# A change to a kernel

A Trainium2 kernel in Tile for eight cores. Each change is traced through the code before it is run; then its result is given, and at the end why.

## The inputs

From the reference program:

~~~python
kernel_name = 'mk_adaln_d1_jaxref_r8_88c12a'
_drawn_inputs = setup_float32
def setup_float32(seed: int=0):
    np.random.seed(seed)
    _w = jnp.asarray
    def _L0_attn_setup():
        import math
        import jax, jax.numpy as jnp
        import numpy as np
        B, T, D = (2, 256, 256)
        NH, NKV = (32, 8)
        HD = D // NH
        key = jax.random.key(0)
        kx, kq, kk, kv, ko = jax.random.split(key, 5)
        s = 1.0 / math.sqrt(D)
        return {'x': jax.random.normal(kx, (B, T, D), dtype=jnp.float32), 'wq': jax.random.normal(kq, (D, NH * HD), dtype=jnp.float32) * s, 'wk': jax.random.normal(kk, (D, NKV * HD), dtype=jnp.float32) * s, 'wv': jax.random.normal(kv, (D, NKV * HD), dtype=jnp.float32) * s, 'wo': jax.random.normal(ko, (NH * HD, D), dtype=jnp.float32) * s}
    _L0_attn_in = _L0_attn_setup()
    def _L0_ffn_setup():
        import jax, jax.numpy as jnp
        import numpy as np
        TOP_K = 4
        key = jax.random.key(0)
        ks = jax.random.split(key, 8)
        B, S, D, E, H, HS = (2, 256, 256, 16, 128, 512)
        scaled = lambda k, shape, fan: jax.random.normal(k, shape, jnp.float32) * fan ** (-0.5)
        return {'x': jax.random.normal(ks[0], (B, S, D), jnp.float32), 'w_router': scaled(ks[1], (D, E), D), 'we1': scaled(ks[2], (E, D, H), D), 'we3': scaled(ks[3], (E, D, H), D), 'we2': scaled(ks[4], (E, H, D), H), 'ws1': scaled(ks[5], (D, HS), D), 'ws3': scaled(ks[6], (D, HS), D), 'ws2': scaled(ks[7], (HS, D), HS)}
    _L0_ffn_in = _L0_ffn_setup()
    _L0_c = _w((lambda *s: np.random.randn(*s).astype(np.float32) * 0.05)(2, 256))
    _L0_wmod = _w((lambda *s: np.random.randn(*s).astype(np.float32) * 0.05)(256, 6 * 256) * 256 ** (-0.5))
    _d = {'L0_attn_x': _L0_attn_in['x'], 'L0_attn_wq': _L0_attn_in['wq'], 'L0_attn_wk': _L0_attn_in['wk'], 'L0_attn_wv': _L0_attn_in['wv'], 'L0_attn_wo': _L0_attn_in['wo'], 'L0_ffn_w_router': _L0_ffn_in['w_router'], 'L0_ffn_we1': _L0_ffn_in['we1'], 'L0_ffn_we3': _L0_ffn_in['we3'], 'L0_ffn_we2': _L0_ffn_in['we2'], 'L0_ffn_ws1': _L0_ffn_in['ws1'], 'L0_ffn_ws3': _L0_ffn_in['ws3'], 'L0_ffn_ws2': _L0_ffn_in['ws2'], 'L0_c': _L0_c, 'L0_wmod': _L0_wmod}
    _x0 = _d['L0_attn_x']
    _d['L0_attn_x'] = jax.random.normal(jax.random.fold_in(jax.random.key(0), 1), (2, 1024, 256), dtype=_x0.dtype)
    del _x0
    return _d
def setup_float32(seed=0):
    import zlib
    import numpy as np
    out = dict(_drawn_inputs(seed))
    spreads = {}
    factors = {}
    for name, (base, spread) in spreads.items():
        noise = np.random.default_rng([zlib.crc32(name.encode()), seed]).standard_normal(out[name].shape)
        drawn = base * np.exp(spread * noise) if base else spread * noise
        out[name] = jnp.asarray(drawn.astype(out[name].dtype))
    for name, factor in factors.items():
        out[name] = (out[name] * factor).astype(out[name].dtype)
    return out
def setup_inputs():
    return {k: jnp.asarray(v).astype(jnp.bfloat16) for k, v in setup_float32(0).items()}
~~~

## The kernel

This version passes the check below.

~~~python
import concourse.bass as bass
from concourse import mybir
from concourse.libnrt import (
    PhysicalAddress,
    get_dma_mask_from_physical,
    logical_to_physical_core_id,
)
BF = mybir.dt.bfloat16
F32 = mybir.dt.float32
ACT = mybir.ActivationFunctionType
ALU = mybir.AluOpType
AX = mybir.AxisListType
ENG = mybir.EngineType
ALL8 = ("core_a", "core_b", "hbm")
QUAD = ("core_b", "hbm")
EPS = 1e-5
def input_shard_spec():
    return {
        "L0_attn_x": ("core_a", None, None),
        "L0_c": ("core_a", None),
        "L0_attn_wq": (None, QUAD),
        "L0_attn_wk": (None, QUAD),
        "L0_attn_wv": (None, QUAD),
    }
def core_plan(arm):
    me = arm.logical
    base = me - me % 8
    phys = [
        logical_to_physical_core_id(base + r, arm.node_id_4, trn_type="TRN2")
        for r in range(8)
    ]
    masks = [get_dma_mask_from_physical(phys[me % 8], p) for p in phys]
    return me % 8, phys, masks
def pick(mask, n, taken=0):
    free = [e for e in range(16) if (mask & ~taken) >> e & 1]
    assert len(free) >= n
    return sum(1 << e for e in free[:n])
CHUNKS = [[(0, 1), (2, 3)], [(4, 5)], [(6, 7)]]
def kernel(tc, ins, outs):
    nc = tc.nc
    x_d = ins["L0_attn_x"]
    out_d = outs[0]
    V, S, G, T, SY = nc.vector, nc.scalar, nc.gpsimd, nc.tensor, nc.sync
    n_of = [sum(32 * len(g) for g in c) for c in CHUNKS]
    where = {}
    for ci, c in enumerate(CHUNKS):
        off = 0
        for g in c:
            for qi in g:
                where[qi] = (ci, g, off)
            off += 32 * len(g)
    pid = SY.partition_id()
    rq = pid % 4
    with (
        tc.sbuf_pool(name="const", bufs=1) as cp,
        tc.sbuf_pool(name="work", bufs=2) as wp,
        tc.psum_pool(name="ps_s", bufs=2) as ps_s,
        tc.psum_pool(name="ps_o", bufs=1) as ps_o,
        tc.psum_pool(name="ps_m", bufs=3) as ps_m,
    ):
        yall = [cp.tile([n, 4, 64], BF, name=f"yall{i}") for i, n in enumerate(n_of)]
        gath = [cp.tile([n, 8, 256], BF, name=f"gath{i}") for i, n in enumerate(n_of)]
        def mt(shape, dt, name):
            return ps_m.tile(shape, dt, name=name, tag="m")
        xsb = cp.tile([128, 8, 256], BF, name="xsb")
        xt = x_d[0].rearrange("(t p) d -> p t d", p=128)
        ccol = cp.tile([128, 2], BF, name="ccol")
        wqr = cp.tile([128, 2, 64], BF, name="wqr")
        wkr = cp.tile([128, 2, 16], BF, name="wkr")
        wv = cp.tile([128, 2, 16], BF, name="wv")
        wmod = cp.tile([128, 2, 1536], BF, name="wmod")
        wmv = ins["L0_wmod"].rearrange("(p k) c -> p k c", k=2)
        warm = cp.tile([1, 2], F32, name="warm")
        SY.dma_start(out=xsb[:, 0:1, :], in_=xt[:, 0:1, :])
        S.dma_start(out=ccol[:], in_=ins["L0_c"].rearrange("o (p k) -> (o p) k", k=2))
        S.dma_start(out=wqr[:], in_=ins["L0_attn_wq"].rearrange("(p k) c -> p k c", k=2))
        SY.dma_start(out=wmod[:, :, 0:512], in_=wmv[:, :, 0:512])
        SY.dma_start(out=wkr[:], in_=ins["L0_attn_wk"].rearrange("(p k) c -> p k c", k=2))
        SY.dma_start(out=xsb[:, 1:2, :], in_=xt[:, 1:2, :])
        SY.dma_start(out=wv[:], in_=ins["L0_attn_wv"].rearrange("(p k) c -> p k c", k=2))
        SY.dma_start(out=xsb[:, 2:4, :], in_=xt[:, 2:4, :])
        SY.dma_start(out=xsb[:, 4:8, :], in_=xt[:, 4:8, :])
        wo = cp.tile([128, 2, 256], BF, name="wo")
        wr = cp.tile([128, 2, 2, 16], BF, name="wr")
        w1 = cp.tile([128, 16, 2, 128], BF, name="w1")
        w3 = cp.tile([128, 16, 2, 128], BF, name="w3")
        w2 = cp.tile([128, 16, 256], BF, name="w2")
        s1 = cp.tile([128, 2, 512], BF, name="s1")
        s3 = cp.tile([128, 2, 512], BF, name="s3")
        s2 = cp.tile([128, 4, 256], BF, name="s2")
        SY.dma_start(out=wmod[:, :, 512:1536], in_=wmv[:, :, 512:1536])
        SY.dma_start(out=wo[:], in_=ins["L0_attn_wo"].rearrange("(p k) c -> p k c", k=2))
        for h in range(2):
            SY.dma_start(out=wr[:, :, h, :], in_=ins["L0_ffn_w_router"].rearrange("(p k) c -> p k c", k=2))
        SY.dma_start(out=s1[:], in_=ins["L0_ffn_ws1"].rearrange("(p k) c -> p k c", k=2))
        SY.dma_start(out=s3[:], in_=ins["L0_ffn_ws3"].rearrange("(p k) c -> p k c", k=2))
        xres = []
        for ci, c in enumerate(CHUNKS):
            t = cp.tile([n_of[ci], 256], BF, name=f"xres{ci}")
            off = 0
            for g in c:
                L = 32 * len(g)
                xv = x_d[0, 128 * g[0] : 128 * g[0] + 4 * L, :].rearrange("(r i) d -> r i d", r=4)
                SY.dma_start(out=t[off : off + L, :], in_=xv[bass.ds(rq, 1), :, :].rearrange("o i d -> (o i) d"))
                off += L
            xres.append(t)
        SY.dma_start(out=w1[:], in_=ins["L0_ffn_we1"].rearrange("e (p k) h -> p e k h", k=2))
        SY.dma_start(out=w3[:], in_=ins["L0_ffn_we3"].rearrange("e (p k) h -> p e k h", k=2))
        SY.dma_start(out=s2[:], in_=ins["L0_ffn_ws2"].rearrange("(e p) d -> p e d", p=128))
        SY.dma_start(out=w2[:], in_=ins["L0_ffn_we2"].rearrange("e p d -> p e d"))
        identf = cp.tile([128, 128], F32, name="identf")
        ident = cp.tile([128, 128], BF, name="ident")
        mhalf = cp.tile([128, 2], F32, name="mhalf")
        V.memset(mhalf[:], -0.5)
        wqp = cp.tile([128, 2, 2, 128], BF, name="wqp")
        wkp = cp.tile([128, 2, 128], BF, name="wkp")
        V.memset(wqp[:], 0.0)
        V.memset(wkp[:], 0.0)
        vaug = cp.tile([128, 8, 2, 32], BF, name="vaug")
        V.memset(vaug[:], 0.0)
        V.memset(vaug[:, :, :, 8:9], 1.0)
        G.memset(identf[:], 1.0)
        G.affine_select(out=identf[:], in_=identf[:], pattern=[[-1, 128]], compare_op=ALU.is_equal, fill=0.0, base=0, channel_multiplier=1)
        V.tensor_copy(ident[:], identf[:])
        onecol = cp.tile([128, 1], F32, name="onecol")
        iv = identf[:].rearrange("p (c z) -> p z c", z=32)
        V.reduce_sum(onecol[:], iv[:, 8, :], axis=AX.X)
        fold = cp.tile([128, 2, 9], BF, name="fold")
        iw = ident[:].rearrange("p (t g z) -> p t g z", g=2, z=32)
        for t in range(2):
            for kk in range(2):
                qd = wqp[:, kk, :, 64 * t : 64 * t + 64].rearrange("p j (g z) -> p j g z", z=32)
                qs = wqr[:, kk, :].rearrange("p (g t j d) -> p t j g d", g=2, t=2, j=2)[:, t]
                V.tensor_copy(qd[:, :, :, 0:8], qs)
                V.tensor_scalar_mul(qd[:, :, :, 16:24], qs, -1.0)
            kv = wkp[:, :, 64 * t : 64 * t + 64].rearrange("p k (g z) -> p k g z", z=32)
            ks = wkr[:].rearrange("p k (g d) -> p k g d", g=2)
            V.tensor_copy(kv[:, :, :, 0:8], ks)
            V.tensor_scalar_mul(kv[:, :, :, 16:24], ks, -1.0)
        th_c = cp.tile([128, 2], F32, name="th_c")
        sc = cp.tile([128, 2], F32, name="sc")
        sch = cp.tile([128, 2], F32, name="sch")
        sc_hi = cp.tile([128, 2], BF, name="sc_hi")
        sc_lo = cp.tile([128, 2], BF, name="sc_lo")
        S.activation(th_c[:], ccol[:], ACT.Tanh, scale=0.5)
        V.scalar_tensor_tensor(sc[:], th_c[:], 1.0, ccol[:], op0=ALU.add, op1=ALU.mult)
        V.tensor_scalar_mul(sch[:], sc[:], 0.5)
        V.tensor_copy(sc_hi[:], sch[:])
        def vecs(secs, name):
            mvp = mt([128, 4], F32, "mvp")
            for m, sec in enumerate(secs):
                wsec = wmod[:, :, 256 * sec : 256 * sec + 256].rearrange("p k (c l) -> p k l c", l=2)
                for l in range(2):
                    for k in range(2):
                        T.matmul(mvp[:, 2 * m + l : 2 * m + l + 1], lhsT=wsec[:, k, l, :], rhs=sc_hi[:, k : k + 1], start=(k == 0), stop=(k == 1))
            mv = cp.tile([128, 4], F32, name=name)
            V.tensor_copy(mv[:, 0:2], mvp[:, 0:2])
            V.tensor_scalar_add(mv[:, 2:4], mvp[:, 2:4], 1.0)
            return mv
        schb = cp.tile([128, 2, 2, 128], BF, name="schb")
        def gate(sec, name):
            gp = mt([128, 256], F32, "gp")
            n = 0
            for part in range(2):
                for k in range(2):
                    T.matmul(gp[:], lhsT=schb[:, part, k, :], rhs=wmod[:, k, 256 * sec : 256 * sec + 256], start=(n == 0), stop=(n == 3))
                    n += 1
            mag = wp.tile([128, 256], F32, name="mag")
            sg = wp.tile([128, 256], F32, name="sg")
            o = cp.tile([128, 256], F32, name=name)
            S.activation(mag[:], gp[:], ACT.Abs, scale=2.0)
            V.tensor_scalar(sg[:], gp[:], 0.0, 0.5, op0=ALU.is_ge, op1=ALU.subtract)
            V.scalar_tensor_tensor(o[:], mag[:], 0.5, sg[:], op0=ALU.max, op1=ALU.mult)
            return o
        qt = cp.tile([128, 2, 1024], BF, name="qt")
        kt = cp.tile([128, 1024], BF, name="kt")
        blocks = [(0,), (1,), (2, 3), (4, 5), (6, 7)]
        stq = cp.tile([128, 5], F32, name="stq")
        stk = cp.tile([128, 5], F32, name="stk")
        def pre(bi):
            tiles = blocks[bi]
            L = len(tiles)
            t0, n = tiles[0], 128 * L
            tok = slice(128 * t0, 128 * t0 + n)
            mvs = wp.tile([128, 2, 2], F32, name="mvs")
            for i, t in enumerate(tiles):
                st = wp.tile([128, 6], F32, name="st")
                V.bn_stats(st[:], xsb[:, t, :])
                V.bn_aggr(mvs[:, i, :], st[:])
            ve = wp.tile([128, 2], F32, name="ve")
            rstd = wp.tile([128, 2], F32, name="rstd")
            V.tensor_scalar_add(ve[:, :L], mvs[:, :L, 1], EPS)
            G.tensor_tensor(rstd[:, :L], ve[:, :L], mhalf[:, :L], op=ALU.pow)
            xn = wp.tile([128, 2, 256], BF, name="xn")
            for i, t in enumerate(tiles):
                V.tensor_scalar(xn[:, i, :], xsb[:, t, :], mvs[:, i, 0:1], rstd[:, i : i + 1], op0=ALU.subtract, op1=ALU.mult)
            yield
            hp = mt([128, 2, 256], BF, "hp")
            for i in range(L):
                xv = xn[:, i, :].rearrange("p (c k) -> p k c", k=2)
                for k in range(2):
                    T.transpose(hp[:, k, 128 * i : 128 * i + 128], xv[:, k, :], ident[:])
            ht = wp.tile([128, 2, 256], BF, name="ht")
            for k in range(2):
                if bi < 2 and k == 0:
                    S.activation(ht[:, k, :n], hp[:, k, :n], ACT.Identity, bias=mva[:, k : k + 1], scale=mva[:, 2 + k : 3 + k])
                else:
                    V.tensor_scalar(ht[:, k, :n], hp[:, k, :n], mva[:, 2 + k : 3 + k], mva[:, k : k + 1], op0=ALU.mult, op1=ALU.add)
            yield
            kp = mt([128, 256], F32, "kp")
            for k in range(2):
                T.matmul(kp[:, :n], lhsT=wkp[:, k, :], rhs=ht[:, k, :n], start=(k == 0), stop=(k == 1))
            V.tensor_scalar(kt[:, tok], kp[:, :n], onecol[:], -1.0e30, op0=ALU.add, op1=ALU.max, accum_out=stk[:, bi : bi + 1])
            qp = mt([128, 2, 256], F32, "qp")
            for j in range(2):
                for k in range(2):
                    T.matmul(qp[:, j, :n], lhsT=wqp[:, k, j, :], rhs=ht[:, k, :n], start=(k == 0), stop=(k == 1))
            V.tensor_scalar(qt[:, :, tok], qp[:, :, :n], 0.0, -1.0e30, op0=ALU.add, op1=ALU.max, accum_out=stq[:, bi : bi + 1])
            vp = mt([128, 2, 2, 8], F32, "vp")
            for i in range(L):
                for k in range(2):
                    T.matmul(vp[:, i, :, :], lhsT=ht[:, k, 128 * i : 128 * i + 128], rhs=wv[:, k, :], start=(k == 0), stop=(k == 1))
            V.tensor_copy(vaug[:, t0 : t0 + L, :, 0:8], vp[:, :L])
            yield
        scale = 0.5 * 8.0 ** -0.5
        def scores(qi, cs, t):
            n = len(cs)
            sp = ps_s.tile([128, 2, 512], F32, name="sp")
            for i, c in enumerate(cs):
                for g in range(2):
                    r = 32 * (2 * t + g)
                    T.matmul(
                        sp[:, g, 256 * i : 256 * i + 256].rearrange("p (j q) -> p j q", j=2), lhsT=kt[r : r + 32, 128 * c : 128 * c + 128],
                        rhs=qt[r : r + 32, :, 128 * qi : 128 * qi + 128], start=True, stop=True)
            p = wp.tile([128, 2, 512], BF, name="p", bufs=8)
            S.activation(p[:, :, : 256 * n], sp[:, :, : 256 * n], ACT.Exp, scale=scale)
            if cs[-1] == qi:
                for g in range(2):
                    pv = p[:, g, 256 * n - 256 : 256 * n].rearrange("p (j q) -> p j q", q=128)
                    G.affine_select(out=pv, in_=pv, pattern=[[0, 2], [1, 128]], compare_op=ALU.is_ge, fill=0.0, base=0, channel_multiplier=-1)
            return p
        def values(op, qi, cs, t, p):
            for i, c in enumerate(cs):
                for g in range(2):
                    o = 32 * (2 * (c % 2) + g)
                    T.matmul(
                        op[o : o + 32, 256 * t : 256 * t + 256], lhsT=vaug[:, c, g, :], rhs=p[:, g, 256 * i : 256 * i + 256],
                        start=(c < 2 and t == 0), stop=(c + 2 > qi and t == 1), skip_group_check=True)
        ybuf = {}
        def finish_q(op, qi):
            rows = 128 if qi else 64
            osb = wp.tile([128, 512], BF, name="osb")
            V.tensor_copy(osb[:rows, :], op[:rows, :])
            return osb, rows
        def make_y(osb, rows, qi):
            tp = mt([128, 4, 2, 9], F32, "tp")
            for j in range(4):
                T.matmul(tp[:, j, :, :], lhsT=osb[:rows, 128 * j : 128 * j + 128], rhs=fold[:rows, :, :], start=True, stop=True)
            ci, grp, off = where[qi]
            i = grp.index(qi)
            if i == 0:
                ybuf[grp] = wp.tile([128, 2, 64], BF, name="y")
            y = ybuf[grp]
            rec = wp.tile([128, 4, 2, 1], F32, name="rec")
            V.reciprocal(rec[:], tp[:, :, :, 8:9])
            yv = y[:, i, :].rearrange("p (g j d) -> p j g d", g=2, j=4)
            for g in range(2):
                V.tensor_tensor(yv[:, :, g, :], tp[:, :, g, 0:8], rec[:, :, g, :].broadcast_to([128, 4, 8]), op=ALU.mult)
            return i == len(grp) - 1
        def send_y(cc, sem, grp):
            ci, _, off = where[grp[0]]
            y = ybuf[grp]
            L = 32 * len(grp)
            for arm in tc.SwitchCoreId([ENG.Pool], n=256):
                rank, phys, masks = core_plan(arm)
                b4, s = rank - rank % 4, rank % 4
                taken, trs = 0, []
                for r in range(4):
                    m = pick(masks[b4 + r], 4, taken)
                    taken |= m
                    pa = PhysicalAddress.from_phys(phys[b4 + r])
                    lo = L * r % 128
                    trs.append(bass.RemoteDMATransfer(
                        dma_engine_mask=m,
                        srcs=[y[lo : lo + L, L * r // 128, :]],
                        dsts=[bass.Dst(yall[ci][off : off + L, s, :], rid=pa.rid, pnc=pa.pnc, write_sem=sem.sem)],
                    ))
                cc.remote_dma_fused(trs)
        folds = {}
        def ffn(cc, ci):
            n = n_of[ci]
            W = 128 // n
            yield
            yield
            cc.wait_inc(ysem[ci], 16 * len(CHUNKS[ci]), acquire=[yall[ci][:]])
            yield
            ytp = mt([128, 2, n], BF, "ytp")
            yv = yall[ci][:].rearrange("p s e -> p (s e)").rearrange("p (c k) -> p k c", k=2)
            for k in range(2):
                T.transpose(ytp[:, k, :], yv[:, k, :], ident[:n, :n])
            yt = wp.tile([128, 2, n], BF, name="yt")
            V.tensor_copy(yt[:], ytp[:])
            yield
            ap = mt([n, 256], F32, "ap")
            for k in range(2):
                T.matmul(ap[:], lhsT=yt[:, k, :], rhs=wo[:, k, :], start=(k == 0), stop=(k == 1))
            x1 = wp.tile([n, 256], F32, name="x1")
            V.tensor_tensor(x1[:], ap[:], ga[:n, :], op=ALU.mult)
            V.tensor_tensor(x1[:], x1[:], xres[ci][:], op=ALU.add)
            st = wp.tile([n, 6], F32, name="st2")
            mv2 = wp.tile([n, 2], F32, name="mv2")
            V.bn_stats(st[:], x1[:])
            V.bn_aggr(mv2[:], st[:])
            ve = wp.tile([n, 1], F32, name="ve2")
            rstd = wp.tile([n, 1], F32, name="rstd2")
            V.tensor_scalar_add(ve[:], mv2[:, 1:2], EPS)
            G.tensor_tensor(rstd[:], ve[:], mhalf[:n, 0:1], op=ALU.pow)
            yield
            yield
            xn = wp.tile([n, 256], BF, name="xn2")
            V.tensor_scalar(xn[:], x1[:], mv2[:, 0:1], rstd[:], op0=ALU.subtract, op1=ALU.mult)
            yield
            hp = mt([128, 2, n], BF, "hp2")
            xv = xn[:].rearrange("p (c k) -> p k c", k=2)
            for k in range(2):
                T.transpose(hp[:, k, :], xv[:, k, :], ident[:n, :n])
            ht = wp.tile([128, 2, n], BF, name="ht2")
            for k in range(2):
                V.tensor_scalar(ht[:, k, :], hp[:, k, :], mvb[:, 2 + k : 3 + k], mvb[:, k : k + 1], op0=ALU.mult, op1=ALU.add)
            yield
            lp = mt([128, 16], F32, "lp")
            wrv = wr[:].rearrange("p k h e -> p k (h e)")
            for w in range(W):
                for k in range(2):
                    T.matmul(lp[w * n : w * n + n, :], lhsT=ht[:, k, :], rhs=wrv[:, k, w * 16 // W : w * 16 // W + 16], start=(k == 0), stop=(k == 1), skip_group_check=True)
            cw = wp.tile([128, 16], F32, name="cw")
            def router():
                lg = wp.tile([128, 16], F32, name="lg")
                V.tensor_copy(lg[:], lp[:])
                m8 = wp.tile([128, 8], F32, name="m8")
                V.max(m8[:], lg[:])
                nm = wp.tile([128, 1], F32, name="nm")
                V.tensor_scalar_mul(nm[:], m8[:, 0:1], -1.0)
                ex = wp.tile([128, 16], F32, name="ex")
                S.activation(ex[:], lg[:], ACT.Exp, bias=nm[:])
                em = wp.tile([128, 16], F32, name="em")
                sm = wp.tile([128, 1], F32, name="sm")
                V.scalar_tensor_tensor(em[:], lg[:], m8[:, 3:4], ex[:], op0=ALU.is_ge, op1=ALU.mult, accum_out=sm[:])
                rs = wp.tile([128, 1], F32, name="rs")
                V.reciprocal(rs[:], sm[:])
                V.tensor_scalar(cw[:], em[:], rs[:], 0.4, op0=ALU.mult, op1=ALU.mult)
            ne, ns = 16 // W, 4 // W
            order = list(range(ne, ne + ns)) + list(range(ne))
            groups = [order[i : i + 2] for i in range(0, ne + ns, 2)]
            if W == 4:
                groups = [[ne], [0, 1], [2, 3]]
            gt = wp.tile([128, ne + ns, 128], BF, name="gt")
            last = ci == len(CHUNKS) - 1
            def products(slots):
                ab = mt([128, 2, 256], F32, "ab")
                for x, (we, ws) in enumerate(((w1, s1), (w3, s3))):
                    for k in range(2):
                        for w in range(W):
                            m = len(slots)
                            if slots[0] >= ne:
                                c0 = 128 * (ns * w + slots[0] - ne)
                                rhs = ws[:, k, c0 : c0 + 128 * m]
                                o = ab[w * n : w * n + n, x, : 128 * m]
                            else:
                                e0 = w * ne + slots[0]
                                rhs = we[:, e0 : e0 + m, k, :]
                                o = ab[w * n : w * n + n, x, : 128 * m].rearrange("p (e h) -> p e h", h=128)
                            T.matmul(o, lhsT=ht[:, k, :], rhs=rhs, start=(k == 0), stop=(k == 1), skip_group_check=True)
                return ab
            def gated(slots, ab, gg, at):
                wd = 128 * len(slots)
                th = wp.tile([128, 256], F32, name="th", bufs=3)
                S.activation(th[:, :wd], ab[:, 0, :wd], ACT.Tanh, scale=0.5)
                u = wp.tile([128, 256], F32, name="u", bufs=3)
                V.scalar_tensor_tensor(u[:, :wd], th[:, :wd], 1.0, ab[:, 0, :wd], op0=ALU.add, op1=ALU.mult)
                if slots[0] >= ne:
                    V.scalar_tensor_tensor(gg[:, at : at + wd], u[:, :wd], 0.1, ab[:, 1, :wd], op0=ALU.mult, op1=ALU.mult)
                else:
                    for i, sl in enumerate(slots):
                        c = slice(128 * i, 128 * i + 128)
                        V.scalar_tensor_tensor(gg[:, at + 128 * i : at + 128 * i + 128], u[:, c], cw[:, sl : sl + 1], ab[:, 1, c], op0=ALU.mult, op1=ALU.mult)
            def turn(slots, gg):
                gp = mt([128, 4, 128], BF, "gp2")
                for i in range(len(slots)):
                    T.transpose(gp[:, i, :], gg[:, 128 * i : 128 * i + 128], ident[:])
                i = 0
                while i < len(slots):
                    m = 1
                    while i + m < len(slots) and slots[i + m] == slots[i] + m:
                        m += 1
                    if last:
                        S.copy(gt[:, slots[i] : slots[i] + m, :], gp[:, i : i + m, :])
                    else:
                        V.tensor_copy(gt[:, slots[i] : slots[i] + m, :], gp[:, i : i + m, :])
                    i += m
            prev = None
            done, gg, turns = [], None, []
            for gi in range(len(groups) + 1):
                if gi < len(groups):
                    ab = products(groups[gi])
                    if gi == 0:
                        router()
                if prev:
                    if gg is None:
                        gg = wp.tile([128, 512], BF, name="gg")
                    gated(*prev, gg, 128 * len(done))
                    done += prev[0]
                if turns:
                    yield
                    turn(*turns.pop())
                if len(done) >= 3 or gi == len(groups):
                    turns.append((done, gg))
                    done, gg = [], None
                prev = (groups[gi], ab) if gi < len(groups) else None
                yield
            turn(*turns.pop())
            yield
            acc = mt([128, 256], F32, "moe")
            for i, sl in enumerate(order):
                for w in range(W):
                    rw = w2[:, w * ne + sl, :] if sl < ne else s2[:, w * ns + sl - ne, :]
                    T.matmul(acc[w * n : w * n + n, :], lhsT=gt[:, sl, w * n : w * n + n], rhs=rw, start=(i == 0), stop=(i == ne + ns - 1), skip_group_check=True)
                if i % 4 == 3 and i < ne + ns - 1:
                    yield
            xo = wp.tile([n, 256], BF, name="xo")
            if W == 1:
                t2 = wp.tile([128, 256], F32, name="t2f")
                V.tensor_tensor(t2[:], acc[:], gb[:], op=ALU.mult)
                V.tensor_tensor(xo[:], t2[:], x1[:], op=ALU.add)
            else:
                t2 = wp.tile([128, 256], BF, name="t2")
                V.tensor_tensor(t2[:], acc[:], gb[:], op=ALU.mult)
                if W not in folds:
                    f = cp.tile([128, n], BF, name=f"fold{W}")
                    V.tensor_tensor(f[:], ident[:, 0:n], ident[:, n : 2 * n], op=ALU.add)
                    for w in range(2, W):
                        V.tensor_tensor(f[:], f[:], ident[:, w * n : w * n + n], op=ALU.add)
                    folds[W] = f
                fp = mt([n, 256], F32, "fp")
                T.matmul(fp[:], lhsT=folds[W][:], rhs=t2[:], start=True, stop=True)
                V.tensor_tensor(xo[:], fp[:], x1[:], op=ALU.add)
            send_out(cc, osem[ci], ci, xo)
            store(cc, osem[ci], ci)
        def send_out(cc, sem, ci, xo):
            for arm in tc.SwitchCoreId([ENG.Pool], n=256):
                rank, phys, masks = core_plan(arm)
                pa = PhysicalAddress.from_phys(phys[0])
                cc.remote_dma_fused([bass.RemoteDMATransfer(
                    dma_engine_mask=pick(masks[0], 8),
                    srcs=[xo[:]],
                    dsts=[bass.Dst(gath[ci][:, rank, :], rid=pa.rid, pnc=pa.pnc, write_sem=sem.sem)],
                )])
        def store(cc, sem, ci):
            for arm in tc.SwitchCoreId([ENG.Pool, ENG.SP], n=256):
                rank, phys, masks = core_plan(arm)
                if rank == 0:
                    cc.wait_inc(sem, 64, acquire=[gath[ci][:]])
                    off = 0
                    for g in CHUNKS[ci]:
                        L = 32 * len(g)
                        for b in range(2):
                            ov = out_d[b, 128 * g[0] : 128 * g[0] + 4 * L, :].rearrange("(s i) d -> i s d", s=4)
                            SY.dma_start(out=ov, in_=gath[ci][off : off + L, 4 * b : 4 * b + 4, :])
                        off += L
        with tc.collective(
            replica_groups=[list(range(8))],
            shared_outs=[t[:] for t in yall + gath],
            sems=2 * len(CHUNKS),
        ) as cc:
            ysem, osem = cc.sems[: len(CHUNKS)], cc.sems[len(CHUNKS) :]
            with tc.manual_schedule(engines={ENG.PE, ENG.Activation}):
                pres = [pre(bi) for bi in range(len(blocks))]
                next(pres[0])
                mva = vecs((0, 1), "mva")
                next(pres[0])
                next(pres[1])
                next(pres[0])
                V.tensor_tensor(fold[:], iw[:, 0, :, 0:9], iw[:, 1, :, 0:9], op=ALU.add)
                next(pres[1])
                def prep():
                    nonlocal ga, gb, mvb
                    next(pres[1])
                    next(pres[2])
                    yield
                    for bi in range(2, len(blocks)):
                        next(pres[bi])
                        if bi + 1 < len(blocks):
                            next(pres[bi + 1])
                        yield
                        next(pres[bi])
                        if bi == 2:
                            V.tensor_copy(schb[:, 0, :, :], sc_hi[:].unsqueeze(2).broadcast_to([128, 2, 128]))
                            V.tensor_tensor(sc_lo[:], sch[:], sc_hi[:], op=ALU.subtract)
                            V.tensor_copy(schb[:, 1, :, :], sc_lo[:].unsqueeze(2).broadcast_to([128, 2, 128]))
                        yield
                    ga = gate(2, "ga")
                    yield
                    mvb = vecs((3, 4), "mvb")
                    yield
                    gb = gate(5, "gb")
                ga = gb = mvb = None
                bg = [prep()]
                units = []
                for qi in range(8):
                    for c in range(0, qi + 1, 2):
                        for t in range(2):
                            units.append((qi, tuple(range(c, min(c + 2, qi + 1))), t))
                ops = {}
                pend, todo = [], []
                def flush():
                    qi, cs, _, _ = pend[0]
                    if cs[0] == 0:
                        ops[qi] = ps_o.tile([128, 512], F32, name="op")
                    for t in range(2):
                        values(ops[qi], *pend.pop(0))
                    if cs[-1] == qi:
                        todo.append((qi, finish_q(ops[qi], qi)))
                def after():
                    while todo:
                        qi, (osb, rows) = todo.pop(0)
                        if make_y(osb, rows, qi):
                            ci, grp, off = where[qi]
                            send_y(cc, ysem[ci], grp)
                            if grp == CHUNKS[ci][-1]:
                                bg.append(ffn(cc, ci))
                def background():
                    for b in bg[:2]:
                        if next(b, "end") == "end":
                            bg.remove(b)
                for un, (qi, cs, t) in enumerate(units):
                    p = scores(qi, cs, t)
                    after()
                    if len(pend) >= 3:
                        flush()
                    pend.append((qi, cs, t, p))
                    background()
                while pend:
                    flush()
                    after()
                while bg:
                    background()
~~~

## The check

Each version is built for the chip and then run in the instruction-level simulator with its race detector on. The run must end, and the outputs must be finite and agree with the reference within bounds. A version can fail by a data race, a semaphore race, a deadlock, NaN or inf, wrong values, a read of memory that it has not written, or a refusal by the build. The simulator fills memory that was never written with NaN and refuses most reads of bytes that still belong to an earlier tile. Tile gives a tile its slot at its first write; tiles of one tag take their slots in the order in which the code first writes them, while other ready work may be reordered; a deadlock over slots is found when the kernel is built. The race detector takes semaphore waits and drains, with what follows from them, as order. Queue order serves between TensorE's matmuls and transposes, except in the row-tile case below; on another engine it does not order a compute instruction's write after an earlier compute instruction's read, whatever the distance. It also counts as data races, when nothing orders them, two engines on one PSUM bank and 32-partition quadrant, reads included; two matmuls from different row tiles of one tiling mode into one bank and quadrant; and two Pool instructions in which different Q7 cores both read or both write the same 16 partitions, the cores being counted from each operand's start partition. A wait on an engine's compute instruction covers its earlier compute instructions. Most reads of SBUF or PSUM bytes last written under another tensor's name are refused, padding included.

## Change 1, to the kernel above

~~~diff
--- before.py
+++ after.py
@@ -122,21 +122,20 @@
         G.memset(identf[:], 1.0)
         G.affine_select(out=identf[:], in_=identf[:], pattern=[[-1, 128]], compare_op=ALU.is_equal, fill=0.0, base=0, channel_multiplier=1)
         V.tensor_copy(ident[:], identf[:])
-        onecol = cp.tile([128, 1], F32, name="onecol")
-        iv = identf[:].rearrange("p (c z) -> p z c", z=32)
-        V.reduce_sum(onecol[:], iv[:, 8, :], axis=AX.X)
         fold = cp.tile([128, 2, 9], BF, name="fold")
         iw = ident[:].rearrange("p (t g z) -> p t g z", g=2, z=32)
         for t in range(2):
-            for kk in range(2):
-                qd = wqp[:, kk, :, 64 * t : 64 * t + 64].rearrange("p j (g z) -> p j g z", z=32)
-                qs = wqr[:, kk, :].rearrange("p (g t j d) -> p t j g d", g=2, t=2, j=2)[:, t]
-                V.tensor_copy(qd[:, :, :, 0:8], qs)
-                V.tensor_scalar_mul(qd[:, :, :, 16:24], qs, -1.0)
-            kv = wkp[:, :, 64 * t : 64 * t + 64].rearrange("p k (g z) -> p k g z", z=32)
-            ks = wkr[:].rearrange("p k (g d) -> p k g d", g=2)
-            V.tensor_copy(kv[:, :, :, 0:8], ks)
-            V.tensor_scalar_mul(kv[:, :, :, 16:24], ks, -1.0)
+            for sg, z0 in ((1.0, 0), (-1.0, 16)):
+                for kk in range(2):
+                    qd = wqp[:, kk].rearrange("p j (g t z) -> p t j g z", g=2, t=2)[:, t, :, :, z0 : z0 + 8]
+                    qs = wqr[:, kk, :].rearrange("p (g t j d) -> p t j g d", g=2, t=2, j=2)[:, t]
+                    V.tensor_scalar_mul(qd, qs, sg)
+                kd = wkp[:].rearrange("p k (g t z) -> p t k g z", g=2, t=2)[:, t, :, :, z0 : z0 + 8]
+                V.tensor_scalar_mul(kd, wkr[:].rearrange("p k (g d) -> p k g d", g=2), sg)
+        msk = cp.tile([128, 2], F32, name="msk")
+        iz = identf[:].rearrange("p (g t z) -> p t g z", g=2, t=2)
+        for t in range(2):
+            V.reduce_sum(msk[:, t : t + 1], iz[:, t], axis=AX.XY)
         th_c = cp.tile([128, 2], F32, name="th_c")
         sc = cp.tile([128, 2], F32, name="sc")
         sch = cp.tile([128, 2], F32, name="sch")
@@ -173,7 +172,7 @@
             V.scalar_tensor_tensor(o[:], mag[:], 0.5, sg[:], op0=ALU.max, op1=ALU.mult)
             return o
         qt = cp.tile([128, 2, 1024], BF, name="qt")
-        kt = cp.tile([128, 1024], BF, name="kt")
+        kt = cp.tile([128, 2, 1024], BF, name="kt")
         blocks = [(0,), (1,), (2, 3), (4, 5), (6, 7)]
         stq = cp.tile([128, 5], F32, name="stq")
         stk = cp.tile([128, 5], F32, name="stk")
@@ -210,7 +209,8 @@
             kp = mt([128, 256], F32, "kp")
             for k in range(2):
                 T.matmul(kp[:, :n], lhsT=wkp[:, k, :], rhs=ht[:, k, :n], start=(k == 0), stop=(k == 1))
-            V.tensor_scalar(kt[:, tok], kp[:, :n], onecol[:], -1.0e30, op0=ALU.add, op1=ALU.max, accum_out=stk[:, bi : bi + 1])
+            S.activation(kt[:, 1, tok], kp[:, :n], ACT.Copy, scale=msk[:, 1:2])
+            V.tensor_scalar(kt[:, 0, tok], kp[:, :n], msk[:, 0:1], -1.0e30, op0=ALU.mult, op1=ALU.max, accum_out=stk[:, bi : bi + 1])
             qp = mt([128, 2, 256], F32, "qp")
             for j in range(2):
                 for k in range(2):
@@ -223,29 +223,25 @@
             V.tensor_copy(vaug[:, t0 : t0 + L, :, 0:8], vp[:, :L])
             yield
         scale = 0.5 * 8.0 ** -0.5
-        def scores(qi, cs, t):
-            n = len(cs)
+        def scores(qi, c):
             sp = ps_s.tile([128, 2, 512], F32, name="sp")
-            for i, c in enumerate(cs):
+            for t in range(2):
                 for g in range(2):
-                    r = 32 * (2 * t + g)
                     T.matmul(
-                        sp[:, g, 256 * i : 256 * i + 256].rearrange("p (j q) -> p j q", j=2), lhsT=kt[r : r + 32, 128 * c : 128 * c + 128],
-                        rhs=qt[r : r + 32, :, 128 * qi : 128 * qi + 128], start=True, stop=True)
-            p = wp.tile([128, 2, 512], BF, name="p", bufs=8)
-            S.activation(p[:, :, : 256 * n], sp[:, :, : 256 * n], ACT.Exp, scale=scale)
-            if cs[-1] == qi:
-                for g in range(2):
-                    pv = p[:, g, 256 * n - 256 : 256 * n].rearrange("p (j q) -> p j q", q=128)
-                    G.affine_select(out=pv, in_=pv, pattern=[[0, 2], [1, 128]], compare_op=ALU.is_ge, fill=0.0, base=0, channel_multiplier=-1)
+                        sp[:, g, 256 * t : 256 * t + 256].rearrange("p (j q) -> p j q", j=2), lhsT=kt[64 * g : 64 * g + 64, t, 128 * c : 128 * c + 128],
+                        rhs=qt[64 * g : 64 * g + 64, :, 128 * qi : 128 * qi + 128], start=True, stop=True)
+            p = wp.tile([128, 2, 512], BF, name="p", bufs=6)
+            S.activation(p[:], sp[:], ACT.Exp, scale=scale)
+            if c == qi:
+                pv = p[:].rearrange("p g (j q) -> p (g j) q", q=128)
+                G.affine_select(out=pv, in_=pv, pattern=[[0, 8], [1, 128]], compare_op=ALU.is_ge, fill=0.0, base=0, channel_multiplier=-1)
             return p
-        def values(op, qi, cs, t, p):
-            for i, c in enumerate(cs):
-                for g in range(2):
-                    o = 32 * (2 * (c % 2) + g)
-                    T.matmul(
-                        op[o : o + 32, 256 * t : 256 * t + 256], lhsT=vaug[:, c, g, :], rhs=p[:, g, 256 * i : 256 * i + 256],
-                        start=(c < 2 and t == 0), stop=(c + 2 > qi and t == 1), skip_group_check=True)
+        def values(op, qi, c, p):
+            for g in range(2):
+                o = 32 * (2 * (c % 2) + g)
+                T.matmul(
+                    op[o : o + 32, :], lhsT=vaug[:, c, g, :], rhs=p[:, g, :],
+                    start=(c < 2), stop=(c + 2 > qi), skip_group_check=True)
         ybuf = {}
         def finish_q(op, qi):
             rows = 128 if qi else 64
@@ -327,7 +323,7 @@
             ht = wp.tile([128, 2, n], BF, name="ht2")
             for k in range(2):
                 V.tensor_scalar(ht[:, k, :], hp[:, k, :], mvb[:, 2 + k : 3 + k], mvb[:, k : k + 1], op0=ALU.mult, op1=ALU.add)
-            yield
+            yield "hold"
             lp = mt([128, 16], F32, "lp")
             wrv = wr[:].rearrange("p k h e -> p k (h e)")
             for w in range(W):
@@ -407,7 +403,7 @@
                         router()
                 if prev:
                     if gg is None:
-                        gg = wp.tile([128, 512], BF, name="gg")
+                        gg = wp.tile([128, 512], BF, name="gg", bufs=3)
                     gated(*prev, gg, 128 * len(done))
                     done += prev[0]
                 if turns:
@@ -505,20 +501,20 @@
                     gb = gate(5, "gb")
                 ga = gb = mvb = None
                 bg = [prep()]
-                units = []
-                for qi in range(8):
-                    for c in range(0, qi + 1, 2):
-                        for t in range(2):
-                            units.append((qi, tuple(range(c, min(c + 2, qi + 1))), t))
+                units = [(qi, c) for qi in range(8) for c in range(qi + 1)]
                 ops = {}
                 pend, todo = [], []
                 def flush():
-                    qi, cs, _, _ = pend[0]
-                    if cs[0] == 0:
-                        ops[qi] = ps_o.tile([128, 512], F32, name="op")
-                    for t in range(2):
-                        values(ops[qi], *pend.pop(0))
-                    if cs[-1] == qi:
+                    qi = pend[0][0]
+                    batch = [w for w in pend if w[0] == qi][:2]
+                    if len(batch) < 2 and batch[0][1] != qi:
+                        return
+                    del pend[: len(batch)]
+                    for _, c, p in batch:
+                        if c == 0:
+                            ops[qi] = ps_o.tile([128, 512], F32, name="op")
+                        values(ops[qi], qi, c, p)
+                    if c == qi:
                         todo.append((qi, finish_q(ops[qi], qi)))
                 def after():
                     while todo:
@@ -528,16 +524,22 @@
                             send_y(cc, ysem[ci], grp)
                             if grp == CHUNKS[ci][-1]:
                                 bg.append(ffn(cc, ci))
+                held = []
                 def background():
                     for b in bg[:2]:
-                        if next(b, "end") == "end":
+                        if b is not bg[0] and b in held:
+                            continue
+                        step = next(b, "end")
+                        if step == "end":
                             bg.remove(b)
-                for un, (qi, cs, t) in enumerate(units):
-                    p = scores(qi, cs, t)
+                        elif step == "hold":
+                            held.append(b)
+                for qi, c in units:
+                    p = scores(qi, c)
                     after()
-                    if len(pend) >= 3:
+                    if len(pend) >= 2:
                         flush()
-                    pend.append((qi, cs, t, p))
+                    pend.append((qi, c, p))
                     background()
                 while pend:
                     flush()
~~~

### Trace

1. Hunks in order.
 - Setup: `onecol` goes. The columns of `wqp`/`wkp` change from (t g z) to (g t z). A new `msk` [128,2] F32 appears.
 - `kt` grows to [128,2,1024].
 - `pre`: `kp` is read twice, by ScalarE into `kt[:, 1, tok]` and by VectorE into `kt[:, 0, tok]`.
 - `scores`/`values`: a unit becomes (qi, c), K is 64 rows, `p` has bufs 6 and the mask is one instruction.
 - `ffn`: `yield "hold"`; `gg` gets bufs=3.
 - Driver: `units`, `flush`, `background` with `held`.

2. Weight layout. `qd` is `wqp[:, kk]` viewed as p t j g z, indexed at t and z0:z0+8, giving [128,2,2,8]. `qs` is p t j g d at t, also [128,2,2,8]. Column 64g+32t+z0+d of plane j therefore receives head (g,t,j), with sign sg. `kd` is [128, k, g, 8], matching `wkr` as p k g d. The earlier memsets zero z = 8..15 and 24..31. The product over a 32-row group is q·k + (−q)(−k) = 2 q·k, and `scale` still carries 0.5. Consistent.

3. Is `msk` right, and written before use? `iz` is `identf` as p t g z, so `iz[:, t]` is [128,2,32] and its sum is 1 exactly where bit 5 of the partition equals t. Partition 0 gives (1,0), 32 gives (0,1), 64 gives (1,0), 127 gives (0,1). The output is F32. Both columns are written in setup, ahead of the first `next(pres[0])`. The dropped `onecol` added 1 to row 8 of each 32-row group, where q is 0, so no score depended on it. No reader of `onecol` remains.

4. `kt` writes. `S.activation(kt[:, 1, tok], kp[:, :n], ACT.Copy, scale=msk[:, 1:2])` reads PSUM and writes bf16 in SBUF with a per-partition F32 scale; the Trainium skill's ScalarE pages allow scale as a [128,1] pointer and PSUM operands. The VectorE write has one PSUM tensor, two scalars and the F32 `accum_out`. Could both engines read bank `kp` at once? That would be a collision, since the PSUM page counts reads against reads. Tile orders two engines' accesses to one bank of one tensor, so the pair is serialized. The halves t=0 and t=1 are disjoint bytes.

5. `scores` operands. `lhsT=kt[64g:64g+64, t, 128c:+128]` is 64×128, and `rhs` is qt [64, 2, 128]. Masked rows of k are zero, so the other t's q rows add nothing. The output is `sp[:, g, 256t:256t+256]`. `sp` is 4 KiB, two banks, and g selects the bank.
 Do different row tiles meet in one bank? Row tile 0 (g=0) writes bank 0 of the slot and row tile 64 (g=1) writes bank 1, for both t. Slot reuse preserves that pairing. The two t matmuls share a row tile and a bank, where TensorE order serves. The second `start=True` clears the bank's bits but not its data, and nothing accumulates later. PSUM use is 2·2 + 1 + 3 = 8 banks, as before.

6. Exp covers all 1024 columns of `p`, all written. Mask: `p[:]` as p (g j) q has g stride 512 = 4·128, so it merges into 8 blocks of 128. The condition q − p ≥ 0 keeps key ≤ query. The instruction starts at partition 0 on both operands, so the Q7 cores match.

7. `values`: `op[o:o+32, :]` takes 512 columns of `p[:, g, :]`, one bank, in order (t j q), the order `make_y` slices with j over 4. For qi=2: c=0 starts quadrants 0,1; c=1 starts and stops quadrants 2,3; c=2 has start False and adds onto 0,1, with stop. For qi=0 only 64 rows are written and `rows` is 64. All contractions use 128 rows, so no second row tile arises.

8. Readiness: is any block scored before it is traced? Unit u runs prep step u+1 after its scores. Step 1 finishes block 1 (tile 1), step 3 tiles 2,3, step 5 tiles 4,5, step 7 tiles 6,7.
 - Unit 0 is (0,0): block 0 was finished before the loop.
 - Unit 1 is (1,0): tile 1 after step 1.
 - Unit 3 is (2,0): tile 2 after step 3.
 - Unit 6 is (3,0); unit 10 is (4,0), after step 5; qi=6 begins at unit 21.

 Steps 8, 9, 10 make `ga`, `mvb`, `gb` by unit 9. `vaug` for a tile comes with the same step as its `kt`.

9. `flush` by hand.
 - u2: pend [00,10] gives batch [00], diagonal, todo 0.
 - u3: [10,11], todo 1.
 - u5: [20,21].
 - u7: [22], todo 2.
 - u8: [30,31].
 - u10: [32,33], todo 3.
 - u11: `make_y(3)` sends (2,3) and appends `ffn(0)`, after prep ended at u9.

 Does the early return spin? A lone non-diagonal entry is needed. In the loop len(pend) ≥ 2, and a non-diagonal entry is followed by one of its own qi. In the final `while pend`, the last entry is (7,7). It ends. `ops[qi]` is made at c == 0 only after the previous qi's `finish_q`, so one `op` slot suffices. Live `p` peaks at 3 of 6.

10. `held`: only a generator that is not `bg[0]` is skipped, so `bg[0]` always advances and the last loop drains. A held ffn has x1 and ht2 live; at most two ffns run, and those tags have two slots. In tag "m", a held ffn keeps nothing; the front one keeps one `ab` or `moe` across ticks, plus at most two during a tick. Three slots hold. Could the pause block a peer? All cores trace the same order, and each `wait_inc` follows its own `send_y` or `send_out`; counts 16 per group and 64 are unchanged.

11. Space: `kt` +2 KiB, `gg` +1 KiB, `p` −4 KiB. Net shrinkage.

12. Weighing. No fault was found. The riskiest new access is the pair of reads of `kp` by ScalarE and VectorE, closed by Tile's same-bank ordering; next comes the 64-row tiling, closed by g choosing both row tile and bank. Residual doubt lies in builder acceptance of Copy with a pointer scale and of the two-axis reduce. The forecast is a pass.

Verdict before the run: it passes the check (chance of passing: 87 in 100).

### Result

The version passed the check.

## Why change 1 passed

A near version deadlocked:

~~~text
concourse.bass_interp.DeadlockException: Deadlock detected!
Tile gg_1826 (needed by I-1831, InstTensorScalarPtr from kernel.py::378) is waiting for a slot of tag 'gg' (without tag= or offset=, a tile's tag is its name) of pool 'work' (bufs=2); all of that tag's slots are held by gg_1703, gg_1810.
Tile gp2_1843 (needed by I-1844, InstMatmult from kernel.py::386) is waiting for a slot of tag 'm' of pool 'ps_m' (bufs=3); all of that tag's slots are held by ab_1775, ab_1805, ab_1817.
If the tiles on a line above must be live at the same time, raise bufs= for their tag or give some of them another tag.
[cut]
~~~

From that version to this one:

~~~diff
--- before.py
+++ after.py
@@ -324,5 +324,5 @@
             for k in range(2):
                 V.tensor_scalar(ht[:, k, :], hp[:, k, :], mvb[:, 2 + k : 3 + k], mvb[:, k : k + 1], op0=ALU.mult, op1=ALU.add)
-            yield
+            yield "hold"
             lp = mt([128, 16], F32, "lp")
             wrv = wr[:].rearrange("p k h e -> p k (h e)")
@@ -404,5 +404,5 @@
                 if prev:
                     if gg is None:
-                        gg = wp.tile([128, 512], BF, name="gg")
+                        gg = wp.tile([128, 512], BF, name="gg", bufs=3)
                     gated(*prev, gg, 128 * len(done))
                     done += prev[0]
@@ -525,8 +525,14 @@
                             if grp == CHUNKS[ci][-1]:
                                 bg.append(ffn(cc, ci))
+                held = []
                 def background():
                     for b in bg[:2]:
-                        if next(b, "end") == "end":
+                        if b is not bg[0] and b in held:
+                            continue
+                        step = next(b, "end")
+                        if step == "end":
                             bg.remove(b)
+                        elif step == "hold":
+                            held.append(b)
                 for qi, c in units:
                     p = scores(qi, c)
~~~

The easiest place to break is two `ffn` generators advanced together by `for b in bg[:2]`, because both draw on tag "m" (three slots) and on `gg`. The near version's message names both tags as full. `gg_1826` waits while `gg_1703` and `gg_1810` hold both slots. The transpose tile `gp2_1843` waits while `ab_1775`, `ab_1805` and `ab_1817` hold all of "m".

An `ab` is freed only after `gated` has read it, and `gated` writes `gg`; an old `gg` is freed only after `turn` has read it through a `gp2`, which needs an "m" slot. Two chunks inside the expert loop can therefore close a cycle; the message does not name the chunk of each tile.

Here `yield "hold"` stands before `lp`, and `if b is not bg[0] and b in held: continue` stops the second chunk there until the first ends. So only one chunk at a time draws `ab`, `gg` and `gp2`. The front generator is never skipped, so the loop still drains. `bufs=3` on `gg` adds a slot besides; whether either edit alone suffices is not run. The rule, that a tile waits for a slot of its tag, comes from the message.

On a chip. No chip run of this version is shown, and a pass in the simulator leaves that open.

The trace in hindsight. The forecast was right. Step 10 decided it: it found that the held chunk keeps nothing in "m" and that `bg[0]` always advances. It did not follow the `gg`, `gp2`, `ab` cycle that the hold prevents, and took `gg` only as space in step 11.

Step 8 is right in "Steps 8, 9, 10 make `ga`, `mvb`, `gb` by unit 9": after the first yield come two per block for three blocks, so step 7 ends on the last block's yield, and step 8 makes `ga`, 9 `mvb`, 10 `gb`; step 10 runs in unit 9, so that count holds. 

The result settles step 12's doubts about Copy with a pointer scale and the two-axis reduce for the build and simulator only.

To carry over. When interleaved generators draw tiles from shared tags, follow which tile each one keeps across a yield and which slot must come free before that tile's reader can run; where the tag's slots do not cover them all, raise `bufs=` for it or check that a hold point lies before the first such tile and that the front generator is never held.
